# A change to a kernel

A Trainium2 kernel in Tile. Each change is traced through the code before it is run; then its result is given, and at the end why.

## The inputs

From the reference program:

~~~python
kernel_name = 'mk_cond_resid_d1_seqx_r4_586c96'
~~~

The reference program's inputs, by name, type and shape:

~~~text
x: float32 [128, 64, 1024]
cond_512: float32 [128, 128]
L0_cond_weights: float32 [4, 64, 64, 3]
L0_cond_biases: float32 [4, 64]
L0_cond_mod_w: float32 [4, 64, 128]
L0_cond_mod_b: float32 [4, 64]
~~~

## The kernel

This version passes the check below. Parts that the changes do not touch are left out, as marked.

~~~python
from contextlib import ExitStack
import concourse.bass as bass
import concourse.tile as tile
from concourse import mybir
from concourse._compat import with_exitstack
F32 = mybir.dt.float32
AF = mybir.ActivationFunctionType
ALU = mybir.AluOpType
PSUM = bass.MemoryType.PSUM
NL = 4
C = 64
K = 3
EPS = 1e-8
SCALE = 1.0 / float((C * K**2) ** 0.5)
BLUR2 = [x / 32.0 for x in (1.0, 6.0, 15.0, 20.0, 15.0, 6.0, 1.0)]
@with_exitstack
def kernel_body(
    ctx: ExitStack,
    tc: tile.TileContext,
    x: bass.AP,
    x_ends: bass.AP,
    params_s: bass.AP,
# ... lines 23 to 25 left out
):
    nc = tc.nc
    NP, P, NXC = x.shape
    B = 2 * NP
    NQ = B // 4
    HB = B // 2
    NT = 9
    T, Bo = slice(0, C), slice(C, P)
    HALF = (T, Bo)
    nc_v, nc_a, nc_g = nc.vector, nc.scalar, nc.gpsimd
    ctx.enter_context(tc.manual_schedule())
    const = ctx.enter_context(tc.tile_pool(name="const", bufs=1))
    setup = ctx.enter_context(tc.tile_pool(name="setup", bufs=2))
    wd_pool = ctx.enter_context(tc.tile_pool(name="wd_pool", bufs=4))
    s_pool = ctx.enter_context(tc.tile_pool(name="s_pool", bufs=4))
    r_pool = ctx.enter_context(tc.tile_pool(name="r_pool", bufs=2))
    wf_pool = ctx.enter_context(tc.tile_pool(name="wf_pool", bufs=3))
    tpool = ctx.enter_context(tc.tile_pool(name="tpool", bufs=2))
    mpool = ctx.enter_context(tc.tile_pool(name="mpool", bufs=1))
    gpool = ctx.enter_context(tc.tile_pool(name="gpool", bufs=1))
    ps_conv = ctx.enter_context(tc.tile_pool(name="ps_conv", bufs=2, space=PSUM))
    ps_w = ctx.enter_context(tc.tile_pool(name="ps_w", bufs=1, space=PSUM))
    ps_y = ctx.enter_context(tc.tile_pool(name="ps_y", bufs=1, space=PSUM))
    N1 = 16
    PS = C + N1 + 2 * NL
    par_s = const.tile([P, PS + 2 * C + B - N1], F32, name="par_s")
    KC = K * C
    par = const.tile([P, 8 * KC + 2 * C], F32, name="par")
# ... lines 54 to 63 left out
    def mwT(l):
        if l == 3:
            return par[:, cuts[1] - C : cuts[1]]
        at = 0 if l == 2 else PS + C * l
        return par_s[:, at : at + C]
    def styT(bs):
        at = C if bs.stop <= N1 else PS + 2 * C - N1
        return par_s[:, at + bs.start : at + bs.stop]
    def weights(at):
        return par[:, at : at + KC].rearrange("i (k o) -> i k o", k=K)
# ... lines 74 to 76 left out
    NX = 2
    PL = NXC // 3
    Xs = [const.tile([P, 2, NXC + 8], F32, name=f"X{i}") for i in range(NX)]
    for t in Xs:
        nc_g.memset(t[:, :, NXC:], 0.0)
    def load(q, planes=slice(0, 3), cs=range(2)):
        if q < NQ:
            at = slice(planes.start * PL, planes.stop * PL)
            for c in cs:
                nc.sync.dma_start(Xs[q % NX][:, c, at], x[2 * q + c, :, at])
    one = const.tile([P, 1], F32, name="one")
    eps = const.tile([P, 1], F32, name="eps")
    Z = const.tile([P, C], F32, name="Z")
    E = const.tile([P, NT, C], F32, name="E")
    idb = const.tile([P, K + 1, C], F32, name="idb")
# ... lines 92 to 97 left out
    def gate(q, c=slice(0, 2)):
        nc_v.memset(Xs[q % NX][:, c, 0:1], 0.0)
    Xe = const.tile([P, 2, HB, K], F32, name="Xe")
    def unit(pool, name):
        if pool is ps_w:
            return [pool.tile([P, 512], F32, tag=f"u{r}", name=f"{name}_{r}") for r in range(2)]
        t = pool.tile([P, 2, 512], F32, tag="u", name=name)
        return [t[:, r, :] for r in range(2)]
    NB = 342
    Y = ps_y.tile([P, 2, 512], F32, name="Y")
    def zeros_to_y(sets, n, start=True):
        for i in range(sets):
            rows = HALF[i % 2]
            for cols in HALF:
                nc.tensor.matmul(
                    Y[cols, i % 2, :n].rearrange("c (a o) -> c a o", o=32),
                    Z[rows],
                    Z[rows, None, :32].to_broadcast([C, n // 32, 32]),
                    start=start,
                    stop=True,
                    skip_group_check=not start,
                )
    sc, ssq, var, dm, nw = (
        const.tile([P, NL, B], F32, name=n) for n in ("sc", "ssq", "var", "dm", "nw")
    )
    wsq = const.tile([P, NL, K, C], F32, name="wsq")
    q2 = const.tile([P, NL, C], F32, name="q2")
    mbs = const.tile([P, NL], F32, name="mbs")
    REP = 4
    def by_layer(ps, bs):
        n = bs.stop - bs.start
        w = n if bs.start else REP * n
        return ps[:, : NL * w].rearrange("c (l b) -> c l b", l=NL)[:, :, :n]
    def product_of(ps, bs, cols, l, v):
        if bs.start:
            return by_layer(ps, bs)[cols, l], v
        n = bs.stop
        dst = ps[cols, l * REP * n : (l + 1) * REP * n]
        return dst.rearrange("c (a b) -> c a b", a=REP), v[:, None, :].to_broadcast(
            [v.shape[0], REP, n]
        )
    def mod_matmul(bs, ps, ls=range(NL)):
        for l in ls:
            for cols in HALF:
                dst, v = product_of(ps, bs, cols, l, styT(bs))
                nc.tensor.matmul(dst, mwT(l), v, start=True, stop=True)
    def mod_scale(bs, src, ls):
        m = mbs[:, ls, None].to_broadcast([P, ls.stop - ls.start, bs.stop - bs.start])
        nc_v.scalar_tensor_tensor(
            sc[:, ls, bs], by_layer(src, bs)[:, ls], SCALE, m, op0=ALU.mult, op1=ALU.add
        )
    def mod_by_layer(bs, src, dst, f):
        for l in range(NL):
            nc_a.activation(
                dst[:, l, bs], by_layer(src, bs)[:, l], f, bias=mbs[:, l : l + 1], scale=SCALE
            )
    def mod_square(bs, ls=slice(0, NL)):
        nc_v.tensor_mul(ssq[:, ls, bs], sc[:, ls, bs], sc[:, ls, bs])
    def q2_first():
        nc_v.tensor_reduce(
            q2[T, 2],
            wsq[T, 2].rearrange("i k o -> i o k"),
            axis=mybir.AxisListType.X,
            op=ALU.add,
        )
    def q2_sum(ls, eng=nc_v):
        eng.tensor_add(q2[T, ls], wsq[T, ls, 0, :], wsq[T, ls, 1, :])
        eng.tensor_add(q2[T, ls], q2[T, ls], wsq[T, ls, 2, :])
# ... lines 166 to 178 left out
    def var_root(bs, src, ls=slice(0, NL), dst=None, eng=nc_a):
        src = by_layer(src, bs)[:, ls]
        dst = dm[:, ls, bs] if dst is None else dst
        nc_a.activation(dst, src, AF.Abs_reciprocal_sqrt, bias=eps)
        if eng is nc_a:
            nc_a.activation(var[:, ls, bs], src, AF.Identity, bias=eps)
        else:
            eng.tensor_scalar(var[:, ls, bs], src, EPS, None, op0=ALU.add)
    d2 = const.tile([P, 16], F32, name="d2")
    d3 = const.tile([P, 16], F32, name="d3")
    n2 = const.tile([P, 16], F32, name="n2")
    def newton(v, y, n):
        nc_v.tensor_mul(n, y, v)
        nc_v.scalar_tensor_tensor(n, n, -0.5, y, op0=ALU.mult, op1=ALU.mult)
        nc_v.scalar_tensor_tensor(y, n, 1.5, y, op0=ALU.add, op1=ALU.mult)
    def newton_half(src, y, n):
        nc_a.activation(y, src, AF.Abs_reciprocal_sqrt, bias=eps)
        nc_v.scalar_tensor_tensor(n, src, EPS, y, op0=ALU.add, op1=ALU.mult)
        nc_v.scalar_tensor_tensor(n, n, -0.5, y, op0=ALU.mult, op1=ALU.mult)
    def first_inverse(bs, ps):
        y, n = dm[:, :, bs], nw[:, :, bs]
        newton_half(by_layer(ps, bs), y, n)
        nc_v.scalar_tensor_tensor(y, n, 1.5, y, op0=ALU.add, op1=ALU.mult)
# ... lines 202 to 214 left out
    def first_var(bs, ps):
        nc_v.tensor_scalar(var[:, :, bs], by_layer(ps, bs), EPS, None, op0=ALU.add)
    def var_newton(bs, ls=slice(0, NL)):
        newton(var[:, ls, bs], dm[:, ls, bs], nw[:, ls, bs])
    ALT, ODD, DOWN = slice(0, 4, 2), slice(1, 4, 2), (slice(3, 4), slice(1, 2))
    tA, tB, tBn, tC, t0, t3, td, tb = (
        const.tile([P, NQ, 2], F32, name=n) for n in ("tA", "tB", "tBn", "tC", "t0", "t3", "td", "tb")
    )
    def table(eng, t, bs, upper, lower, src, mul):
        qs = slice(bs.start // 4, bs.stop // 4)
        for rows, sel in ((T, upper), (Bo, lower)):
            sel = sel if isinstance(sel, tuple) else (sel,)
            n = 2 // len(sel)
            for i, s in enumerate(sel):
                v = src.rearrange("c (q s) -> c q s", s=4)[rows, :, s]
                dst = t[rows, qs, n * i : n * (i + 1)]
# ... lines 231 to 235 left out
    def table_A(bs, d):
        table(nc_v, tA, bs, slice(0, 4, 3), slice(1, 3), sc[:, 3, bs], d)
    def table_B(bs, eng=nc_g):
        table(eng, tB, bs, ALT, DOWN, sc[:, 2, bs], sc[:, 1, bs])
    def table_Bn(bs):
        qs = slice(bs.start // 4, bs.stop // 4)
        nc_g.tensor_scalar_mul(tBn[:, qs], tB[:, qs], -1.0)
    def table_0(bs):
        table(nc_g, t0, bs, ALT, ODD, sc[:, 0, bs], 1.0)
    def table_C(bs, eng=nc_g):
        table(eng, tC, bs, slice(0, 2), slice(2, 4), dm[:, 1, bs], dm[:, 0, bs])
    def table_3(bs):
        table(nc_g, t3, bs, ALT, ODD, dm[:, 3, bs], var[:, 3, bs])
        table(nc_g, td, bs, slice(0, 2), slice(2, 4), dm[:, 3, bs], 1.0)
    def table_b(bs):
        table(nc_g, tb, bs, slice(0, 2), slice(2, 4), oc[:, bs], 1.0)
    def blur_scale(ks):
        for i in ks:
            nc_v.tensor_scalar(idb[:, i], idn, BLUR2[i], None, op0=ALU.mult)
    def blur_matmul(ps, ks):
# ... lines 256 to 260 left out
        for k in ks:
            for r, rows in enumerate(HALF):
                b, i, j, lo = plan[r][k]
                for cols in HALF:
# ... lines 265 to 272 left out
    def blur_copy(ps):
        for r, i, j, at in ((0, 0, 4, 0), (1, 4, 8, 0), (0, 8, 9, 4)):
            nc_a.copy(E[:, i:j].rearrange("c e i -> c (e i)"), ps[r][:, C * at : C * (at + j - i)])
# ... lines 276 to 278 left out
    def scaled_copy(eng, dst, src, f):
        if eng is nc_a:
            nc_a.activation(dst, src, AF.Copy, scale=f)
        else:
            eng.tensor_scalar(dst, src, f, None, op0=ALU.mult)
    w3x = const.tile([P, 5, C], F32, name="w3x")
    w2n = const.tile([P, 5, C], F32, name="w2n")
    def split_weights():
        nc_g.tensor_copy(w3x[:, :K], w3)
        nc_g.tensor_scalar_mul(w2n[:, :K], woi[2], -1.0)
        for t, src in ((w3x, w3), (w2n, woi[2])):
            nc_g.tensor_add(t[:, K:], src[:, : K - 1], src[:, 1:])
    DIRECT = 3
    def scale3(q, engs=(nc_a, nc_a)):
        wd = []
        src = w3 if q < DIRECT else w3x
        n = src.shape[1]
        for j in range(2):
            t = wd_pool.tile([P, 5, C], F32, tag="wd", name=f"wd{q}_{j}")
            scaled_copy(engs[j], t[:, :n], src, tA[:, q, j : j + 1])
            wd.append(t)
        chain[q] = wd
    def tap_matmul(ps, wd, at, n, weight, taps, first=False, last=False):
        for r, rows in enumerate(HALF):
            for c, cols in enumerate(HALF):
                nc.tensor.matmul(
                    ps[r][cols, at * C : (at + n) * C],
                    weight[rows],
                    wd[c if r == 0 else 1 - c][rows, taps],
                    start=first,
                    stop=last,
                    skip_group_check=True,
                )
    def s_tiles(q):
        t = s_pool.tile([P, 2, 8, C], F32, tag="S", name=f"S{q}")
        return [t[:, r] for r in range(2)], t
    def flat(t):
        return t.rearrange("c a o -> c (a o)")
    EVEN = slice(0, K, 2)
    def stage1(q, pool=None, engs=(nc_a, nc_a), between=None):
        wd = chain[q]
        ps = unit(pool or ps_w, f"psS{q}")
        for k, (at, at1) in enumerate(((0, 3), (3, 1), (1, 4))):
            tap_matmul(ps, wd, at, 2, woi[2][:, k, :], EVEN, first=k == 0)
            tap_matmul(ps, wd, at1, 1, woi[2][:, k, :], slice(1, 2), last=k == K - 1)
# ... lines 324 to 330 left out
    def stage1_a(q, ps=None):
        ps = ps or unit(ps_w, f"psS{q}")
        wd = chain[q]
        tap_matmul(ps, wd, 2, 2, w2n[:, 0, :], EVEN, first=True)
        tap_matmul(ps, wd, 3, 2, w2n[:, 2, :], EVEN)
        tap_matmul(ps, wd, 1, 1, w2n[:, 1, :], slice(1, 2))
        st, t = s_tiles(q)
        for r in range(2):
            scaled_copy(nc_a, flat(st[r][:, :4]), ps[r][:, C : 5 * C], tBn[:, q, r : r + 1])
        chain[q] = wd, ps, st, t
    def stage1_b(q):
        wd, ps, st, t = chain[q]
        tap_matmul(ps, wd, 2, 1, w2n[:, 3, :], slice(3, 4))
        tap_matmul(ps, wd, 4, 1, w2n[:, 4, :], slice(4, 5), last=True)
        for r in range(2):
            p1 = st[r][:, 0:1, :].to_broadcast([P, 2, C])
            sums = ps[r][:, 2 * C : 6 * C].rearrange("c (a b o) -> c a b o", a=2, b=2)[:, :, 0]
            nc_v.scalar_tensor_tensor(
                st[r][:, 4:6, :], sums, tB[:, q, r : r + 1], p1, op0=ALU.mult, op1=ALU.subtract
            )
        nc_g.tensor_add(t[:, :, 2], t[:, :, 2], t[:, :, 0])
        chain[q] = st
        whole[q] = t
# ... lines 354 to 356 left out
    def tap_differences():
        d = Ed[:, :4].rearrange("c (a b) o -> c a b o", a=2)
        for b in range(2):
            nc_g.tensor_sub(d[:, :, b], E[:, 4 * b : 4 * b + 5 : 4], E[:, 2:7:4])
        nc_g.tensor_sub(Ed[:, 4:], E[:, 3:8:4], E[:, 5:6].to_broadcast([P, 2, C]))
    def share_sums(q):
        t = whole[q]
        nc_v.tensor_add(t[:, :, 6:8], t[:, :, 1:5:3], t[:, :, 2:6:3])
    def chain_matmul(dst, weight, st, slots, last=False):
        for r, rows in enumerate(HALF):
            for c, cols in enumerate(HALF):
                nc.tensor.matmul(
                    dst[r][cols],
                    weight[rows],
                    st[c if r == 0 else 1 - c][rows, slots, :],
                    start=False,
                    stop=last,
                    skip_group_check=True,
                )
    def share(q, ps):
        at = [NB + 4 + i * C for i in range(3)]
        p12, p34 = ([b[:, i:j] for b in ps] for i, j in zip(at, at[1:]))
        chain_matmul(p12, E[:, 2], chain[q], slice(6, 7))
        chain_matmul(p34, E[:, 6], chain[q], slice(6, 7))
        chain_matmul(p34, E[:, 5], chain[q], slice(7, 8), True)
        shared_ps[q] = [b[:, at[0] : at[2]] for b in ps]
    def share_copy(q):
        ps = unit(ps_w, f"psR{q}")
        for r in range(2):
            src = shared_ps[q][r].rearrange("c (a o) -> c a o", a=2)
            nc_a.copy(
                ps[r][:, C : 5 * C].rearrange("c (a b o) -> c a b o", a=2, b=2),
                src[:, :, None, :].to_broadcast([P, 2, 2, C]),
            )
        shared_ps[q] = ps
    def stage2_rest(q):
        ps = shared_ps.pop(q)
        block = lambda i, n=1: [b[:, i * C : (i + n) * C] for b in ps]
        apart = [b[:, : 4 * C].rearrange("c (a b o) -> c a b o", a=2, b=2)[:, :, 0] for b in ps]
# ... lines 396 to 410 left out
        )
        for n, (dst, weight, slots) in enumerate(plan):
            chain_matmul(dst, weight, chain[q], slots, n == len(plan) - 1)
        return ps
    def stage2(q, pool=None, engs=(nc_a, nc_a), between=None):
        if q in shared_ps:
            ps = stage2_rest(q)
        else:
            ps = opened.pop(q, None)
            taps = range(9) if ps is None else range(3, 9)
            ps = stage2_taps(q, taps, ps or unit(pool or ps_w, f"psR{q}"))
        if between:
            between()
        t = r_pool.tile([P, 2, 9, C], F32, tag="R", name=f"R{q}")
# ... lines 425 to 429 left out
    def stage2_taps(q, taps, ps):
        st = chain[q]
        for n in taps:
# ... lines 433 to 435 left out
            else:
                a, lo, m = slice(4, 6), (e + 3) // 2, 2
            for r, rows in enumerate(HALF):
                for c, cols in enumerate(HALF):
                    src = st[c if r == 0 else 1 - c]
                    nc.tensor.matmul(
# ... lines 442 to 449 left out
    TAPS = slice(3, 9, 2), slice(4, 9, 2), slice(0, 3)
    def tap(kind, g):
        return range(9)[TAPS[kind]][g]
    def new_w(q):
        Wq[q] = (
            wf_pool.tile([P, 9, 2, C], F32, tag="Wf", name=f"Wf{q}"),
            wf_pool.tile([P, 3, K, 2, C], F32, tag="H", name=f"H{q}"),
        )
    def tap_shares():
        nc_g.tensor_sub(Wd[:, 0], woi[0][:, 0, :], woi[0][:, 1, :])
        nc_g.tensor_sub(Wd[:, 1], w0s[1][:, 2, :], w0s[1][:, 1, :])
    def blocks(ps, at):
        return [b.rearrange("c (a o) -> c a o", o=C)[:, at, :] for b in ps]
    def same_row(dst, weight, t, slots, first=False, last=False):
        for r, rows in enumerate(HALF):
            for c, cols in enumerate(HALF):
                nc.tensor.matmul(
                    dst[r][cols],
                    weight[rows],
                    t[rows, c, slots, :],
                    start=first,
                    stop=last,
                    skip_group_check=True,
                )
    def stage3_out(q, ps, at, n, engs=(nc_a, nc_a)):
        W = Wq[q][0]
        for r in range(2):
            src = ps[r][:, : n * C].rearrange("c (a o) -> c a o", o=C)
            scaled_copy(engs[r], W[:, at : at + n, r], src, t0[:, q, r : r + 1])
    def r_sums(q, eng):
        t = chain[q]
        eng.tensor_add(t[:, :, 7:9], t[:, :, 2:6:3], t[:, :, 3:7:3])
    shared_w = {}
    def stage3_b(q, ps):
        new_w(q)
        t = chain[q]
        plan = (
            (slice(0, 3), w0s[2][:, 2, :], slice(0, 7, 3)),
            (slice(0, 2), w0s[2][:, 1, :], slice(1, 5, 3)),
            (slice(0, 2), w0s[2][:, 0, :], slice(2, 6, 3)),
            (slice(3, 4), w0s[0][:, 0, :], slice(0, 1)),
            (slice(4, 5), w0s[1][:, 0, :], slice(1, 2)),
            (slice(4, 5), w0s[1][:, 1, :], slice(0, 1)),
            (slice(5, 7), w0s[0][:, 1, :], slice(7, 9)),
        )
        for i, (at, weight, slots) in enumerate(plan):
            same_row(blocks(ps, at), weight, t, slots, i == 0, i == len(plan) - 1)
        pw = shared_w[q] = unit(ps_w, f"psW{q}")
        src = blocks(ps, slice(5, 7))
        for i, f in enumerate((1.0, 1.0 / 3.0)):
            for dst, v in zip(blocks(pw, slice(i, i + 3, 2)), src):
                scaled_copy(nc_a, dst, v, f)
        stage3_out(q, ps, 0, 5)
    def stage3_a(q):
        t, pw = chain[q], shared_w.pop(q)
        plan = (
            (slice(0, 3, 2), Wd[:, 0], slice(3, 7, 3)),
            (slice(0, 3, 2), w0s[0][:, 2, :], slice(1, 5, 3)),
            (slice(1, 4, 2), Wd[:, 1], slice(2, 6, 3)),
            (slice(1, 2), w0s[1][:, 0, :], slice(4, 5)),
        )
        for i, (at, weight, slots) in enumerate(plan):
            same_row(blocks(pw, at), weight, t, slots, last=i == len(plan) - 1)
        stage3_out(q, pw, 5, 4)
    def stage3(q, part, pool=None, engs=(nc_a, nc_a)):
        t = chain[q]
        ps = unit(pool or ps_w, f"psW{q}_{part}")
        if part == 0:
            new_w(q)
        kinds = ((0, 1), (2,))[part]
        n = 0
        for i, kind in enumerate(kinds):
            for k in range(K):
                gs = [g for g in range(K) if 0 <= K * g + kind - k < 7]
                lo, m = gs[0], len(gs)
                first = K * lo + kind - k
                n += 1
                step = len(kinds)
                at = slice(i + step * lo, i + step * (lo + m - 1) + 1, step)
                same_row(
                    blocks(ps, at),
                    w0s[kind][:, k, :],
                    t,
                    slice(first, first + K * (m - 1) + 1, K),
                    n == 1,
                    n == K * len(kinds),
                )
        stage3_out(q, ps, *((3, 6), (0, 3))[part], engs)
        return ps
    def residual(q):
        W = Wq[q][0]
        for r in range(2):
            v = W[:, tap(1, 1), r, :]
            nc_v.scalar_tensor_tensor(v, idn3, t3[:, q, r : r + 1], v, op0=ALU.mult, op1=ALU.add)
    def sum_of(out, x, f, y, op=ALU.add):
        nc_v.scalar_tensor_tensor(out, x, f, y, op0=ALU.mult, op1=op)
    def taps(q):
        W, H_ = Wq[q]
        merged = (*(W[:, i] for i in TAPS), *(H_[:, i] for i in range(3)))
        return [t.rearrange("c g r o -> c g (r o)") for t in merged]
    def combine_a(q):
        chain.pop(q)
        a, b, c, h1, h2, h3 = taps(q)
        sum_of(h1, c, -2.0, a)
        residual(q)
        sum_of(h3, h1, 1.0 / 6.0, b)
    def combine_b(q, steps=range(3)):
        a, b, c, h1, h2, h3 = taps(q)
        plan = (h2, c, -0.5, a), (h1, b, -3.0, h2, ALU.subtract), (h2, h2, -1.0 / 3.0, b)
        for i in steps:
            sum_of(*plan[i])
    NJ = NB + 2
    Ts = {}
    Gs = {}
    A = {}
    SLOT = {0: ("T04", 0), 4: ("T04", 1), 1: ("T12", 0), 2: ("T12", 1), 3: ("T3", 0)}
    BOTH_PAIRS = slice(0, 2)
    PAIR = slice(0, 1), slice(1, 2)
    def plane(buf, i, pairs=BOTH_PAIRS):
        at = PL * (2 - i) if i < 3 else PL * 2 + 1
        return buf[:, pairs, at : at + NJ]
    def t_tile(q, tag):
        if (q, tag) not in Ts:
            Ts[q, tag] = tpool.tile([P, 2, 1 + (tag != "T3"), PL], F32, tag=tag, name=f"{tag}_{q}")
        return Ts[q, tag]
    def g_tile(q):
        if q not in Gs:
            Gs[q] = gpool.tile([P, 2, NXC + 8], F32, tag="G", name=f"G{q}")
        return Xs[q % NX], Gs[q]
    def in3(q, pairs=BOTH_PAIRS):
        if q < NQ:
            X, t = Xs[q % NX], t_tile(q, "T3")
            sum_of(t[:, pairs, 0, :NJ], plane(X, 3, pairs), 1.0, plane(X, 1, pairs), ALU.subtract)
    def in_g01(q, pairs=BOTH_PAIRS):
        if q < NQ:
            X, g = g_tile(q)
            n = 2 * PL + 1
            a, b = X[:, pairs, :n], X[:, pairs, PL : PL + n]
            sum_of(g[:, pairs, PL : PL + n], a, 0.5, b, ALU.subtract)
    def in_g2(q, pairs=BOTH_PAIRS):
        if q < NQ:
            X, g = g_tile(q)
            sum_of(plane(g, 2, pairs), plane(X, 3, pairs), 0.5, plane(X, 2, pairs), ALU.subtract)
    def in1(q, eng):
        if q < NQ:
            t, g = t_tile(q, "T12"), Gs[q]
            eng.tensor_add(t[:, :, 0, :NJ], plane(g, 2), plane(g, 1))
    def in2(q, eng):
        if q < NQ:
            t, g = t_tile(q, "T12"), Gs[q]
            eng.tensor_sub(t[:, :, 1, :NJ], plane(g, 2), plane(g, 1))
    def in04(q, pairs=BOTH_PAIRS):
        if q < NQ:
            t, g = t_tile(q, "T04"), Gs[q]
            a, b = g[:, pairs, :NJ], g[:, pairs, 2 * PL : 2 * PL + NJ]
            both = lambda v, step: bass.AP(
                v.tensor, v.offset, [*(list(d) for d in v.ap[:-1]), [step, 2], [1, NJ]]
            )
            nc_v.tensor_sub(t[:, pairs, :, :NJ], both(a, PL), both(b, 1))
    PIECES = {(0, 3): 12, (0, 1): 12, (0, 2): 12, (1, 3): 8}
    def in_halves(q, m):
        return PIECES.get((q, m), 0)
    ALL, HALVES = (slice(0, NB),), (slice(0, NB // 2), slice(NB // 2, NB))
    def product(q, m, ps, groups=range(K), alone=False):
        W, H_ = Wq[q]
        tag, i = SLOT[m]
        for g in groups:
            for s, rows in enumerate(HALF):
                for c, cols in enumerate(HALF):
                    if m in (0, 4):
                        w = W[rows, tap(m // 2, g), c, :]
                    else:
                        w = H_[rows, m - 1, g, c, :]
                    for at in HALVES if 4 * g + 2 * s + c < in_halves(q, m) else ALL:
                        nc.tensor.matmul(
                            ps[s][cols, at],
                            w,
                            Ts[q, tag][rows, c, i, g + at.start : g + at.stop],
                            start=(g == at.start == 0 and (m == 3 or alone)),
                            stop=(g == K - 1),
                            skip_group_check=True,
                        )
    def m_tile(tag, q, bufs=1):
        return mpool.tile([P, 2, NB], F32, tag=tag, name=f"{tag}_{q}", bufs=bufs)
    m3c, y1w = {}, {}
    def parts(q):
        if isinstance(A[q], list):
            return [(slice(s, s + 1), A[q][s][:, None, :NB]) for s in range(2)]
        return [(slice(0, 2), A[q][:, :, :NB])]
    def banks(q):
        return A[q] if isinstance(A[q], list) else [A[q][:, s] for s in range(2)]
    Y_banks = [Y[:, s] for s in range(2)]
    def open_a(q):
        A[q] = ps_conv.tile([P, 2, 512], F32, tag="u", name=f"psA{q}")
        return banks(q)
    def conv3(q, pool=None):
        if pool:
            A[q] = unit(pool, f"psA{q}")
        elif q not in A:
            open_a(q)
        product(q, 3, banks(q))
    def copy_m3(q):
        m3c[q] = m_tile("m3", q)
        for s, a in parts(q):
            nc_a.copy(m3c[q][:, s], a)
    def conv1(q, *groups):
        product(q, 1, banks(q), groups or range(K))
    def sum1(q):
        y1w[q] = m_tile("y1", q, 2)
        for s, a in parts(q):
            sum_of(y1w[q][:, s], a, 2.0, m3c[q][:, s])
    def conv2(q, *groups):
        product(q, 2, banks(q), groups or range(K))
    def sum2(q, steps=(0, 1)):
        if 0 in steps:
            m3 = m3c.pop(q)
            for s, a in enumerate(banks(q)):
                sum_of(Y[:, s, :NB], m3[:, s], 3.0, a[:, :NB])
        for s, a in parts(q) if 1 in steps else ():
            nc_v.tensor_sub(y1w[q][:, s], y1w[q][:, s], a)
    def conv4(q, *groups):
        product(q, 4, Y_banks, groups or range(K))
    def conv0(q, *groups):
        product(q, 0, banks(q), groups)
    NO = NB + 2
    o_tiles = [const.tile([P, 2, K, NO], F32, name=f"o{i}") for i in range(2)]
    for t in o_tiles:
        nc_g.memset(t[:, :, :, NB:], 0.0)
    os = [t[:, :, :, :NB] for t in o_tiles] * (NQ // 2)
    def output(q, i, s, eng=nc_a):
        d3, add = td[:, q, s : s + 1], tb[:, q, s : s + 1]
        src = (banks(q)[s][:, :NB], y1w[q][:, s], Y[:, s, :NB])[i]
        dst = os[q][:, s, i]
        if eng is nc_a:
            nc_a.activation(dst, src, AF.Identity, bias=add, scale=d3)
        else:
            eng.tensor_scalar(dst, src, d3, add, op0=ALU.mult, op1=ALU.add)
    def store(q, s, planes=slice(0, K), queue=nc.sync):
        queue.dma_start(
            out[q, :, s, planes.start * NO : planes.stop * NO],
            o_tiles[q % 2][:, s, planes].rearrange("c i j -> c (i j)"),
        )
    raw = const.tile([P, 512], F32, name="raw")
    a1, b1s, c0f, c2f, Da, oc = (
        const.tile([P, B], F32, name=n) for n in ("a1", "b1s", "c0f", "c2f", "Da", "oc")
    )
    wsum = const.tile([P, 3, C], F32, name="wsum")
    cc = [const.tile([P, B], F32, name=f"cc{l}") for l in range(2)]
    def weight_sums(*layers):
        for i in layers:
            w = (woi[1], wio[2], wio[3])[i]
            nc_g.tensor_add(wsum[:, i, :], w[:, 0, :], w[:, 1, :])
            nc_g.tensor_add(wsum[:, i, :], wsum[:, i, :], w[:, 2, :])
    w0s = [woi[0]] + [const.tile([P, K, C], F32, name=f"w0s{i}") for i in range(2)]
    idn3 = const.tile([P, C], F32, name="idn3")
    def scaled_weights():
        for t, f in zip(w0s[1:], (1.0 / 3.0, -2.0)):
            nc_g.tensor_scalar_mul(t, woi[0], f)
        nc_g.tensor_scalar_mul(idn3, idn, 1.0 / 3.0)
    def vector_a1(bs):
        nc_g.tensor_mul(a1[:, bs], sc[:, 2, bs], sc[:, 1, bs])
    def vector_Da(bs):
        nc_g.tensor_mul(Da[:, bs], sc[:, 3, bs], dm[:, 2, bs])
    def with_bias(dst, v, l, bs):
        n = bs.stop - bs.start
        nc_g.tensor_mul(dst[:, bs], v[:, bs], bb[:, l : l + 1].to_broadcast([P, n]))
    def vector_c0(bs):
        with_bias(c0f, dm[:, 1], 0, bs)
    def vector_b1(bs):
        with_bias(b1s, sc[:, 2], 1, bs)
    def vector_c2(bs):
        with_bias(c2f, sc[:, 3], 2, bs)
    def const_matmul(l, bs, ps):
        src = c0f if l == 0 else cc[l - 1]
        for cols in HALF:
            nc.tensor.matmul(
                ps[cols, : bs.stop - bs.start], wsum[T, l, :], src[T, bs], start=True, stop=True
            )
    def const_of(l, bs):
        n = bs.stop - bs.start
        at = NB + 4 + l * n
        return Y[:, 0, at : at + n]
    def var_of(bs):
        return Y[:, 0, NB + 4 + 3 * (bs.stop - bs.start) :]
    def const_first(l, bs):
        src = c0f if l == 0 else cc[l - 1]
        for cols in HALF:
            nc.tensor.matmul(
                const_of(l, bs)[cols],
                wsum[T, l, :],
                src[T, bs],
                start=False,
                stop=True,
                skip_group_check=True,
            )
    def const_rest(l, bs, src):
        src = src[:, : bs.stop - bs.start]
        if l == 2:
            nc_v.tensor_mul(oc[:, bs], src, dm[:, 3, bs])
            nc_v.tensor_scalar(oc[:, bs], oc[:, bs], bb[:, 3:4], None, op0=ALU.add)
        else:
            add, f = ((b1s, 2.0), (c2f, 1.0))[l]
            nc_v.tensor_mul(cc[l][:, bs], src, (a1, Da)[l][:, bs])
            nc_v.scalar_tensor_tensor(
                cc[l][:, bs], add[:, bs], f, cc[l][:, bs], op0=ALU.mult, op1=ALU.add
            )
    Xm = const.tile([P, 2, HB, K], F32, name="Xm")
    s0h, a1h, b1h, c1h = (const.tile([P, NQ, 2], F32, name=n) for n in ("s0h", "a1h", "b1h", "c1h"))
    a0r, c0r, Dar, c2r = (const.tile([P, 2, HB], F32, name=n) for n in ("a0r", "c0r", "Dar", "c2r"))
    g1 = const.tile([P, 6, C], F32, name="g1")
    Ye = const.tile([P, 2, HB, 4], F32, name="Ye")
    Ue = const.tile([P, 2, HB, 6], F32, name="Ue")
    Ve = const.tile([P, 2, HB, 6], F32, name="Ve")
    We = const.tile([P, 2, HB, 6], F32, name="We")
    Oe = const.tile([P, HB, 2, K], F32, name="Oe")
    Oc = const.tile([P, HB, 2, K], F32, name="Oc")
    def zeros():
        for t in (Ve, We):
            nc_g.memset(t[:, :, :, 5:6], 0.0)
        nc_g.memset(g1, 0.0)
    def of_half(t, src):
        table(nc_g, t, slice(0, B), slice(0, 2), slice(2, 4), src, 1.0)
    def by_half(v):
        return v.rearrange("c (q h r) -> c h q r", h=2, r=2)
    def quads(t):
        return t.rearrange("c h (q r) -> c h q r", r=2)
    def spread(t, n):
        return t[:, :, :, None].to_broadcast([P, 2, HB, n])
    def both_ends(t):
        return t.rearrange("c q r -> c (q r)")[:, None, :].to_broadcast([P, 2, HB])
    def end_tables(i):
        if i == 0:
            of_half(s0h, sc[:, 0])
            nc_g.tensor_mul(quads(a0r), by_half(dm[:, 1]), by_half(dm[:, 0]))
            nc_g.tensor_copy(quads(c0r), by_half(c0f))
        if i == 1:
            of_half(a1h, a1)
            of_half(b1h, b1s)
        if i == 2:
            of_half(c1h, cc[0])
            nc_g.tensor_copy(quads(Dar), by_half(Da))
            nc_g.tensor_copy(quads(c2r), by_half(c2f))
    def blurred(g, src, k1, k3, part):
        for b, f in list(enumerate((k1, k3, k3, k1)))[2 * part : 2 * part + 2]:
            dst = g[:, b : b + K, :]
            nc_v.scalar_tensor_tensor(dst, src, f, dst, op0=ALU.mult, op1=ALU.add)
    def setup_x():
        nc_v.tensor_tensor(Xm, Xe, spread(both_ends(s0h), K), op=ALU.mult)
    def setup1(part):
        blurred(g1, woi[1], 0.25, 0.75, part)
    def ends_matmul(ps, n, moving, plan):
        for i, (weight, src, dst) in enumerate(plan):
            for r, rows in enumerate(HALF):
                for c, cols in enumerate(HALF):
                    out_ = ps[r][cols, : HB * n].rearrange("c (b j) -> c b j", j=n)
                    d = dst(r) if callable(dst) else dst
# ... lines 806 to 813 left out
    def in_psum(t, n):
        return t[:, :, : HB * n].rearrange("c h (b j) -> c h b j", j=n)
    def mirrored(w, i, by):
        return lambda r, c: w[:, (i, K - 1 - i)[(r, c)[by]], :]
    def ends0(ps):
        w = [mirrored(wio[0], i, 1) for i in range(K)]
        ends_matmul(
            ps,
            K,
            Xm,
            (
                (w[2], slice(0, 3), slice(0, 3)),
                (w[1], slice(0, 2), slice(1, 3)),
                (w[0], slice(0, 1), slice(2, 3)),
            ),
        )
    def rest0(t):
        nc_v.tensor_tensor(Ye[:, :, :, 1:], in_psum(t, K), spread(a0r, K), op=ALU.mult)
    def add0():
        nc_v.tensor_tensor(Ye[:, :, :, 0], Ye[:, :, :, 1], c0r, op=ALU.add)
# ... lines 834 to 848 left out
    def rest1(t):
        nc_v.tensor_tensor(Ue, in_psum(t, 6), spread(both_ends(a1h), 6), op=ALU.mult)
    def rest1_outer():
        dst = Ue[:, :, :, :K]
        nc_v.tensor_tensor(dst, dst, spread(both_ends(c1h), K), op=ALU.add)
    def rest1_inner():
        dst = Ue[:, :, :, 5]
        nc_v.tensor_tensor(dst, dst, both_ends(c1h), op=ALU.add)
        dst = Ue[:, :, :, 3]
        nc_v.scalar_tensor_tensor(dst, both_ends(b1h), 0.25, dst, op0=ALU.mult, op1=ALU.add)
# ... lines 859 to 871 left out
    def rest2(t):
        nc_v.tensor_tensor(Ve[:, :, :, :5], in_psum(t, 5), spread(Dar, 5), op=ALU.mult)
    def add2():
        dst = Ve[:, :, :, :2]
        nc_v.tensor_tensor(dst, dst, spread(c2r, 2), op=ALU.add)
    def blur_side(s, part):
        src, dst = ((Ve, We), (We, Ve), (Ve, We))[part]
        nc_v.tensor_tensor(dst[:, s, :, :5], src[:, s, :, :5], src[:, s, :, 1:], op=ALU.add)
# ... lines 880 to 892 left out
    def rest3(t):
        scale = td.rearrange("c q r -> c (q r)")[:, :, None].to_broadcast([P, HB, K])
        for e in range(2):
            nc_v.scalar_tensor_tensor(
                Oe[:, :, e], in_psum(t, K)[:, e], 0.125, scale, op0=ALU.mult, op1=ALU.mult
            )
    def edges(q, planes):
        o = os[q].rearrange("c r i j -> c r j i")
        at, step = ((0, NB - 1), (0, NB - 2))[planes.start > 0]
        return o[:, :, at : step + 1 : step, planes], 2 * q
    LATER_ENDS = NQ - 7
    def correct(q, planes, eng=nc_g):
        src, b = edges(q, planes)
        at = slice(b, b + 2)
        if eng is nc_a:
            eng.copy(Oc[:, at, :, planes], src)
        else:
            eng.tensor_sub(Oc[:, at, :, planes], src, Oe[:, at, :, planes])
    def gather(q):
        for planes in (slice(1, K), slice(0, 1)):
            correct(q, planes, nc_a if q < LATER_ENDS else nc_g)
    def correct_all(n):
        nc_v.tensor_sub(Oc[:, : 2 * n], Oc[:, : 2 * n], Oe[:, : 2 * n])
        store_ends(0, n)
    def store_ends(i, j, queue=nc.sync):
        at = slice(12 * i, 12 * j)
        queue.dma_start(out_ends[:, at], Oc.rearrange("c b e j -> c (b e j)")[:, at])
    PART = slice(0, 16), slice(16, 32), slice(32, B)
    pm = [unit(ps_conv, f"psM{i}") for i in range(2)]
    BOTH = nc_a, nc_v
    LATER = slice(PART[0].stop, B)
# ... lines 924 to 964 left out
    weight_sums(0)
    stage1(0, None, BOTH, lambda: mod_matmul(LATER, pm[1][1], (0, 1)))
    q2_sum(L01)
    opened[0] = stage2_taps(0, range(3), unit(ps_w, "psR0"))
    var_matmul(first, pm[0][1], (0, 1, 3))
    scale3(1)
    first_inverse(first, pm[0][1])
    table_C(first, nc_v)
    scale3(2)
    first_var(first, pm[0][1])
    stage2(0, None, BOTH)
    in_g01(0, PAIR[0])
    mod_matmul(LATER, pm[1][1], (2, 3))
    nc_a.copy(raw[:, :n_later], pm[1][1][:, :n_later])
    for of in (vector_c0, vector_a1, vector_b1, table_3, vector_Da, vector_c2):
        of(first)
    weight_sums(1, 2)
    stage1(1, ps_conv)
    in_g01(0, PAIR[1])
    in3(0)
    stage3(0, 0, None, BOTH)
    stage3(0, 1, ps_conv, BOTH)
    const_first(0, first)
    stage1(2)
    combine_a(0)
    gate(1)
    load(1)
    const_rest(0, first, const_of(0, first))
    in_g2(0)
    split_weights()
    in1(0, nc_v)
    combine_b(0)
    in2(0, nc_v)
    stage2(1, ps_conv)
    conv3(0)
    copy_m3(0)
    const_first(1, first)
    const_rest(1, first, const_of(1, first))
    stage3(1, 0)
    mod_by_layer(LATER, raw, sc, AF.Identity)
    conv1(0)
    const_first(2, first)
    sum1(0)
    in04(0)
    gate(NX)
    load(NX)
    in3(1)
    const_rest(2, first, const_of(2, first))
    table_b(first)
    for of in (table_B, vector_a1, table_0, vector_b1, vector_c2):
        of(PART[1])
    table_Bn(slice(0, PART[1].stop))
    stage3(1, 1, ps_conv)
    mod_by_layer(LATER, raw, ssq, AF.Square)
    scale3(3)
    opened[2] = stage2_taps(2, range(3), unit(ps_w, "psR2"))
    conv2(0)
    REST = PART[2]
    SLOTS = {9: (ends0, rest0), 10: (ends1, rest1), 12: (ends2, rest2), 23: (ends3, rest3)}
    def high(n):
        return Y[:, 1, NB + 4 : NB + 4 + n]
    SMALL = {
        1: (0, PART[1]),
        2: (1, PART[1]),
        3: (2, PART[1]),
        4: (0, REST),
        5: (1, REST),
        6: (2, REST),
    }
    def small(q):
        l, bs = SMALL[q]
        dst = high(bs.stop - bs.start)
        src = c0f if l == 0 else cc[l - 1]
        for cols in HALF:
            nc.tensor.matmul(
                dst[cols], wsum[T, l, :], src[T, bs], start=False, stop=True, skip_group_check=True
            )
    def small_rest(q):
        l, bs = SMALL[q]
        const_rest(l, bs, high(bs.stop - bs.start))
    def layers(i, j):
        return REST, slice(i, j)
    EXTRA = {
        (1, 1): lambda: (small_rest(1), tap_shares()),
        (2, 1): lambda: (small_rest(2), var_root(REST, Y[:, 0])),
        (2, 2): lambda: (table_B(REST), table_Bn(REST), vector_a1(REST)),
        (3, 0): lambda: (var_newton(*layers(2, 3)), var_newton(*layers(0, 2))),
        (3, 1): lambda: (table_A(REST, dm[:, 2, REST]), small_rest(3)),
        (3, 2): lambda: (
            table_b(PART[1]),
            table_0(REST),
            vector_b1(REST),
            vector_c0(REST),
        ),
    }
    times = const.tile([P, 3, 2], F32, name="times")
    def last_factors():
        for i, f in enumerate((2.0, -1.0, 3.0)):
            nc_g.tensor_scalar_mul(times[:, i], td[:, NQ - 1], f)
    TABLES = {
        4: lambda: (table_C(REST), vector_c2(REST), vector_Da(REST), tap_differences()),
        5: lambda: table_3(REST),
        6: zeros,
        7: last_factors,
        8: lambda: (end_tables(0), end_tables(1)),
        9: lambda: end_tables(2),
    }
    SIDE = {
        4: lambda: var_newton(*layers(3, 4)),
        5: lambda: small_rest(4),
        6: lambda: small_rest(5),
        7: lambda: (small_rest(6), table_b(REST)),
        8: lambda: setup1(0),
        9: setup_x,
        10: lambda: (add0(), setup1(1)),
        11: rest1_outer,
        12: rest1_inner,
        13: add2,
        14: lambda: (blur_side(0, 0), blur_side(1, 0)),
        15: lambda: (blur_side(0, 1), blur_side(1, 1)),
        16: lambda: (blur_side(0, 2), blur_side(1, 2)),
        NQ - 6: lambda: correct_all(LATER_ENDS),
    }
    def extra(*at):
        EXTRA.get(at, lambda: None)()
    def side(work, q):
        work.get(q, lambda: None)()
    AHEAD = 3
    FIRST = AHEAD + 1
    def sharing(q):
        return FIRST < q < NQ - 4
    def late(q):
        return q < NQ - 2
    def outputs(q, i):
        for r in range(2):
            output(q, i, r)
            if late(q):
                store(q, r, slice(i, i + 1))
    def early_turn(q):
        n, c, s = q + 1, q + 2, q + 3 + (q >= AHEAD)
        twice = q == AHEAD
        if q == 1:
            nc.sync.dma_start(Xe, x_ends)
        stage2(c)
        sum2(q)
        if q == 0:
            in_g01(n)
        if q == 1:
            in_g2(n)
            load(n + NX)
        combine_a(n)
        combine_b(n, range(2 if q == 0 else 3))
        if q == 0:
            in_g2(n)
            load(n + NX)
        conv4(q)
        if q == 0:
            var_matmul(PART[1], var_of(PART[1]), start=False)
            var_root(PART[1], var_of(PART[1]))
            in1(n, nc_v)
            in2(n, nc_v)
            combine_b(n, (2,))
            var_newton(PART[1])
            table_A(PART[1], dm[:, 2, PART[1]])
            for of in (table_C, vector_c0):
                of(PART[1])
        if q == 1:
            in1(n, nc_v)
            in2(n, nc_v)
        for i in range(2):
            output(q, 2, i)
        if late(q):
            for i in range(2):
                store(q, i, slice(2, K))
        stage3(c, 0)
        conv3(n)
        copy_m3(n)
        extra(q, 0)
        if q in SMALL:
            l, bs = SMALL[q]
            nc_v.memset(high(bs.stop - bs.start), 0.0)
        if q:
            in04(n)
        in3(c)
        if q > 1:
            in_g01(c)
        stage3(c, 1)
        conv0(q, 0)
        if q in SMALL:
            small(q)
        if q == 2:
            var_matmul(REST, Y[:, 0], start=(0,))
        conv1(n, 0)
        if twice:
            stage1(s - 1)
        else:
            stage1_a(s)
        conv1(n, 1, 2)
        outputs(q, 1)
        if q > 1:
            in_g2(c)
            if q < AHEAD:
                load(c + NX)
        extra(q, 1)
        sum1(n)
        if q == 0:
            in04(n)
        if q == 1:
            in_g01(c)
        conv0(q, 1)
        if twice:
            stage1_a(s)
        else:
            stage1_b(s)
        if q == 0:
            table_3(PART[1])
            vector_Da(PART[1])
        conv0(q, 2)
        for i in range(2):
            output(q, 0, i)
        gather(q)
        conv2(n, 0)
        if twice:
            stage1_b(s)
        if q == 0:
            in_g01(c)
        if q == 1:
            in_g2(c)
            load(c + NX)
        if q:
            in1(c, nc_g)
            in2(c, nc_g)
        extra(q, 2)
        scale3(s + 1)
        if q == AHEAD - 1:
            scale3(s + 2)
        conv2(n, 1, 2)
        for i in range(2):
            store(q, i, slice(0, 1 if late(q) else K))
    def turn_of(q):
        n, c, s = q + 1, q + 2, q + 4
        entry = q == FIRST
        stage2(c)
        if entry:
            sum2(q)
            conv4(q)
            combine_a(n)
            r_sums(c, nc_v)
        else:
            if q - 1 in SLOTS:
                SLOTS[q - 1][0](banks(q - 1))
            conv2(q)
            r_sums(c, nc_g)
            if q - 1 in SLOTS:
                SLOTS[q - 1][1](A[q - 1])
            sum2(q)
            in2(n, nc_g)
        side(TABLES, q)
        for i in range(3):
            load(c + 1, slice(i, i + 1))
        stage3_b(c, open_a(n))
        if entry:
            conv0(q, 0, 1)
        else:
            combine_a(n)
            conv4(q)
        stage3_a(c)
        combine_b(n)
        conv3(n)
        if entry:
            copy_m3(n)
            stage1_a(s)
        outputs(q, 2)
        if not entry:
            if s < NQ:
                stage1_a(s)
            copy_m3(n)
        in04(n, PAIR[1] if s == NQ else BOTH_PAIRS)
        if sharing(q):
            share_sums(c + 1)
        in_g2(c)
        side(SIDE, q)
        if q in SMALL:
            l, bs = SMALL[q]
            nc_v.memset(high(bs.stop - bs.start), 0.0)
        conv0(q, *((2,) if entry else range(K)))
        if entry:
            conv1(n, 0, 1)
        outputs(q, 1)
        if s < NQ:
            stage1_b(s)
        in_g01(c)
        if sharing(q):
            share(c + 1, banks(q))
            share_copy(c + 1)
        outputs(q, 0)
        if q < LATER_ENDS:
            gather(q)
        conv1(n, *((2,) if entry else range(K)))
        if q in SMALL:
            small(q)
        if s == NQ:
            in3(c)
        sum1(n)
        if s < NQ:
            in3(c)
        if q > LATER_ENDS:
            gather(q - 1)
        if s == NQ - 1:
            in04(c, PAIR[0])
        if s == NQ:
            in04(c)
        in1(c, nc_g)
        if s + 1 < NQ:
            scale3(s + 1)
    for q in range(FIRST):
        early_turn(q)
    for q in range(FIRST, NQ - 3):
        turn_of(q)
    q, n, c = NQ - 3, NQ - 2, NQ - 1
    stage2(c)
    conv2(q)
    in2(n, nc_g)
    stage3(c, 0)
    sum2(q, (0,))
    combine_a(n)
    sum2(q, (1,))
    conv4(q)
    combine_b(n)
    conv3(n)
    outputs(q, 2)
    copy_m3(n)
    in3(c)
    in_g01(c)
    in_g2(c)
    stage3(c, 1)
    conv0(q, 0)
    conv1(n)
    outputs(q, 1)
    sum1(n)
    combine_a(c)
    combine_b(c, (0,))
    conv0(q, 1, 2)
    outputs(q, 0)
    for i in range(2):
        gather(q - i)
    conv2(n)
    sum2(n, (0,))
    combine_b(c, (1,))
    in1(c, nc_v)
    sum2(n, (1,))
    combine_b(c, (2,))
    in2(c, nc_v)
    q, n = NQ - 2, NQ - 1
    conv3(n, ps_w)
    copy_m3(n)
    m1, m3, y1 = m_tile("m1", n), m3c[n], m_tile("y1", n, 2)
    o = os[n]
    add, one_td = tb[:, n], td[:, n]
    two_td, minus_td, three_td = (times[:, i] for i in range(3))
    psA = banks(n)
    col = lambda t, i: t[:, i : i + 1]
    def plus(i, out, src, f, y):
        nc_v.scalar_tensor_tensor(out, src[i][:, :NB], col(f, i), y, op0=ALU.mult, op1=ALU.add)
    def scaled(out, src, f, i):
        nc_a.activation(out, src, AF.Identity, bias=col(add, i), scale=col(f, i))
    for i in range(2):
        scaled(m1[:, i], m3[:, i], one_td, i)
    conv4(q)
    for p in (1, 2):
        for i in range(2):
            output(q, p, i)
            store(q, i, slice(p, p + 1))
    conv1(n)
    in04(n, PAIR[0])
    for i in range(2):
        plus(i, y1[:, i], psA, two_td, m1[:, i])
        scaled(m3[:, i], m3[:, i], three_td, i)
    in04(n, PAIR[1])
    correct(q, slice(1, K))
    conv0(q, *range(K))
    for i in range(2):
        output(q, 0, i)
        store(q, i, slice(0, 1))
    correct(q, slice(0, 1))
    conv2(n)
    q, y1w[n] = n, y1
    for i in range(2):
        plus(i, o[:, i, 1], psA, minus_td, y1[:, i])
        j = 1 - i
        nc_a.activation(m1[:, j], psA[j][:, :NB], AF.Copy, scale=col(one_td, j))
        store(q, i, slice(1, 2))
    nc_v.tensor_add(m3, m3, m1)
    product(q, 4, Y_banks, alone=True)
    for i in range(2):
        plus(i, o[:, i, 2], Y_banks, one_td, m3[:, i])
        store(q, i, slice(2, K))
    correct(q, slice(1, K), nc_v)
    conv0(q, *range(K))
    for i, (eng, queue) in enumerate(zip(BOTH, (nc_a, nc.sync))):
        output(q, 0, i, eng)
        store(q, i, slice(0, 1), queue)
    correct(q, slice(0, 1), nc_v)
    store_ends(LATER_ENDS, NQ)
def kernel(x, cond_512, L0_cond_weights, L0_cond_biases, L0_cond_mod_w, L0_cond_mod_b):
    import numpy as np
    import concourse.bacc as bacc
    from concourse.bass_utils import run_bass_kernel_spmd
    x, cond, wts, bs, mw, mb = (
        np.asarray(a)
        for a in (x, cond_512, L0_cond_weights, L0_cond_biases, L0_cond_mod_w, L0_cond_mod_b)
    )
    B, _, L = x.shape
    ends = np.stack([x[:, :, :3], x[:, :, : L - 4 : -1]])
    ends = ends.reshape(2, B // 4, 2, 2, C, 3).transpose(2, 4, 0, 1, 3, 5)
    NBL = 171
    PL = 2 * NBL + 2
    pad = np.pad(x, ((0, 0), (0, 0), (4, 3 * PL - 4 - L)))
    planes = pad.reshape(B, C, PL, 3).transpose(0, 1, 3, 2)[:, :, ::-1]
    twice = lambda a: np.concatenate([a, a], 0)
    flat = lambda a: a.reshape(C, -1)
    mod = mw.transpose(2, 0, 1)
    by_in, by_out = wts.transpose(0, 2, 3, 1), wts.transpose(0, 1, 3, 2)
    ins = {
        "x": planes.reshape(B // 2, 2 * C, 3 * PL),
        "x_ends": ends.reshape(2 * C, 2, B // 2, 3),
        "params_s": np.concatenate(
            [
                mod[:, 2],
                cond.T[:, :16],
                twice(mb.T),
                twice(bs.T),
                mod[:, 0],
                mod[:, 1],
                cond.T[:, 16:],
            ],
            1,
        ),
        "params": np.concatenate(
            [
                w if len(w) == 2 * C else twice(flat(w))
                for w in (
                    by_in[2],
                    by_in[1][:, ::-1],
                    np.eye(C, dtype=np.float32),
                    mod[:, 3],
                    by_in[3],
                    by_out[2],
                    by_in[0],
                    by_in[1],
                    by_out[0],
                    by_out[1],
                )
            ],
            1,
        ),
    }
    nc = bacc.Bacc("TRN2", target_bir_lowering=False, num_devices=1)
    arrays, args = {}, []
    for name, a in ins.items():
        a = np.ascontiguousarray(a)
        arrays[f"in_{name}"] = a
        args.append(
            nc.dram_tensor(f"in_{name}", a.shape, mybir.dt.from_np(a.dtype), kind="ExternalInput").ap()
        )
    for i, shape in enumerate(([B // 4, 2 * C, 2, 3 * PL], [2 * C, B * 3])):
        args.append(nc.dram_tensor(f"out_{i}", shape, F32, kind="ExternalOutput").ap())
    with tile.TileContext(nc) as tc:
        kernel_body(tc, *args)
    r = run_bass_kernel_spmd(nc, [arrays], core_ids=[0])
    rows, sides = (np.asarray(r.results[0][f"out_{i}"]) for i in range(2))
    rows = rows.reshape(B // 4, 2, C, 2, 3, PL)
    rows = rows.transpose(0, 1, 3, 2, 5, 4).reshape(B, C, 3 * PL)[:, :, :L]
# ... lines 1438 to 1440 left out
~~~

## The check

Each version is built for the chip and then run in the instruction-level simulator with its race detector on. The run must end, and the outputs must be finite and agree with the reference within bounds. A version can fail by a data race, a semaphore race, a deadlock, NaN or inf, wrong values, a read of memory that it has not written, or a refusal by the build. The simulator fills memory that was never written with NaN and refuses most reads of bytes that still belong to an earlier tile. Tile gives a tile its slot at its first write; tiles of one tag take their slots in the order in which the code first writes them, while other ready work may be reordered; a deadlock over slots is found when the kernel is built.

## Change 1, to the kernel above

~~~diff
--- before.py
+++ after.py
@@ -579,7 +579,7 @@
     def in3(q, pairs=BOTH_PAIRS):
         if q < NQ:
             X, t = Xs[q % NX], t_tile(q, "T3")
-            sum_of(t[:, pairs, 0, :NJ], plane(X, 3, pairs), 1.0, plane(X, 1, pairs), ALU.subtract)
+            nc_v.tensor_sub(t[:, pairs, 0, :NJ], plane(X, 3, pairs), plane(X, 1, pairs))
     def in_g01(q, pairs=BOTH_PAIRS):
         if q < NQ:
             X, g = g_tile(q)
@@ -606,9 +606,9 @@
                 v.tensor, v.offset, [*(list(d) for d in v.ap[:-1]), [step, 2], [1, NJ]]
             )
             nc_v.tensor_sub(t[:, pairs, :, :NJ], both(a, PL), both(b, 1))
-    PIECES = {(0, 3): 12, (0, 1): 12, (0, 2): 12, (1, 3): 8}
+    FIRST_HALVES = {(0, 3): 12}
     def in_halves(q, m):
-        return PIECES.get((q, m), 0)
+        return FIRST_HALVES.get((q, m), 0)
     ALL, HALVES = (slice(0, NB),), (slice(0, NB // 2), slice(NB // 2, NB))
     def product(q, m, ps, groups=range(K), alone=False):
         W, H_ = Wq[q]
@@ -662,9 +662,7 @@
         product(q, 2, banks(q), groups or range(K))
     def sum2(q, steps=(0, 1)):
         if 0 in steps:
-            m3 = m3c.pop(q)
-            for s, a in enumerate(banks(q)):
-                sum_of(Y[:, s, :NB], m3[:, s], 3.0, a[:, :NB])
+            sum_of(Y[:, :, :NB], m3c.pop(q), 3.0, A[q][:, :, :NB])
         for s, a in parts(q) if 1 in steps else ():
             nc_v.tensor_sub(y1w[q][:, s], y1w[q][:, s], a)
     def conv4(q, *groups):
@@ -1092,7 +1090,7 @@
     AHEAD = 3
     FIRST = AHEAD + 1
     def sharing(q):
-        return FIRST < q < NQ - 4
+        return FIRST <= q < NQ - 4
     def late(q):
         return q < NQ - 2
     def outputs(q, i):
@@ -1249,7 +1247,7 @@
             nc_v.memset(high(bs.stop - bs.start), 0.0)
         conv0(q, *((2,) if entry else range(K)))
         if entry:
-            conv1(n, 0, 1)
+            conv1(n, 0)
         outputs(q, 1)
         if s < NQ:
             stage1_b(s)
@@ -1260,7 +1258,7 @@
         outputs(q, 0)
         if q < LATER_ENDS:
             gather(q)
-        conv1(n, *((2,) if entry else range(K)))
+        conv1(n, *((1, 2) if entry else range(K)))
         if q in SMALL:
             small(q)
         if s == NQ:
@@ -1298,13 +1296,12 @@
     in_g01(c)
     in_g2(c)
     stage3(c, 1)
-    conv0(q, 0)
     conv1(n)
     outputs(q, 1)
     sum1(n)
     combine_a(c)
     combine_b(c, (0,))
-    conv0(q, 1, 2)
+    conv0(q, *range(K))
     outputs(q, 0)
     for i in range(2):
         gather(q - i)
~~~

### Trace

**Step 1. The diff, hunk by hunk.**
- `in3`: a `scalar_tensor_tensor` (x·1.0 − y) becomes `nc_v.tensor_sub`. It touches X, read in planes 3 and 1, and tile T3.
- `PIECES` becomes `FIRST_HALVES = {(0, 3): 12}`. The products (0,1), (0,2) and (1,3) now issue 342-column matmuls instead of 171-column halves, into A[0] and A[1].
- `sum2`, step 0: two per-bank instructions become one over both banks of Y and of A[q].
- `sharing`: q = FIRST = 4 is now included. This touches S7 slots 6:8, A[4] columns 346:474 and a new `psR7` in ps_w.
- Turn 4: `conv1(n, 0, 1)` / `(2,)` becomes `(0)` / `(1, 2)`, on A[5].
- Tail, q = NQ−3: `conv0(q, 0)` moves down to join groups 1 and 2, on A[NQ−3].

**Step 2. `in3`.** The new line computes `plane(X, 3, pairs)` minus `plane(X, 1, pairs)`, which is the old (3)·1.0 − (1). All operands are fp32 in SBUF across all 128 partitions, so both inputs start in the same quadrant. Output and inputs are [P, pairs, 344]. Same engine, same place in the order; values are equal.

**Step 3. Unsplit products.** The flag is `start=(g == at.start == 0 and (m == 3 or alone))`. Does dropping the halves lose or repeat a clear?
- For (1,3), g=0, `at` = 0:342: start is true once per (s, c), on bank s and the column quadrants of c. The earlier form started on 0:171 and let 171:342 overwrite on clear bits. The same columns get written.
- For (0,1) and (0,2), start is false and conv3(0) has set bits on 0:342, so both forms add.
- Rows read are `g + at.start : g + at.stop`, at most 2+342 = 344 = NJ, which the `in*` writers cover with `:NJ`.
- 342 fp32 is 1368 bytes, inside a 2 KiB bank.
- (0,3) keeps 12, and 4g+2s+c never exceeds 11, so all of it stays split.

No fault here.

**Step 4. `sum2` over two banks.** `sum_of(Y[:, :, :NB], m3c.pop(q), 3.0, A[q][:, :, :NB])`. Is A[q] ever a list? Only `conv3(n, ps_w)` makes a list, for n = NQ−1. Calls of `sum2` reach q = NQ−2 in the tail, whose A came from `conv3(n)` through `open_a`, a [P,2,512] tile.

Shapes: Y slice [P,2,342], m3 tile [P,2,342], A slice [P,2,342]. Only one tensor input is PSUM; the Trainium skill says a second one would be read as zeros, but m3 is in SBUF. The output is fp32, so 4-byte writes. A read across both banks already appears in `sum1` through `parts`.

Ordering: the write to Y must follow `output(q-1, 2, ·)` and the `const_of`/`high` reads; the access history carries this for the larger region as it did for two smaller ones. In PE order `conv2(q)` precedes and `conv4(q)` follows, so a wait on both banks closes no cycle. The pop happens once per q, since `steps=(1,)` does not pop.

**Step 5. Sharing at q = 4: who wrote the inputs?** c = 6, so the index is 7. In early_turn(3), s = 3+3+1 = 7 and `twice` holds: `stage1(6)`, then `stage1_a(7)`, then `stage1_b(7)`, which ends with `chain[q] = st` and `whole[q] = t`. So `whole[7]` exists before turn 4.

`share_sums(7)` reads slots 1,4 and 2,5. Slots 0:4 come from `stage1_a`, 4:6 from `stage1_b`, and slot 2 is adjusted by the Pool add; all precede in code. It writes 6:8, within the 8 allocated. `scale3(7)` ran in early_turn(2) (`scale3(s + 2)`, s=5) with `w3x`, five taps, as stage1_b needs. tBn for q=7 is covered by `table_Bn(slice(0, PART[1].stop))`, quads 0 to 7.

E is complete long before. `Ed` is filled by `tap_differences()` in TABLES[4], issued in turn 4; the first `stage2_rest` now runs in turn 5, still afterwards.

**Step 6. Bits under `share(7, banks(4))`.** These matmuls have start=False at columns 346:410 and 410:474 of A[4]. Are the bits clear? A[4] was opened by `conv3(4)` in early_turn(3); its g=0 matmuls start on each bank and both column halves, which clears the whole 2 KiB bank on those quadrants. After that, conv1(4), conv2(4) and conv0(4) write only 0:342. So the first matmul on each 64-column block overwrites, and E[:,5] with slot 7 adds to p34. For turn 5 the same state is reached by `conv3(5)` in turn 4, after `stage3_b` used the bank. Column 474 is below 512.

Is A[4] still held? `outputs(4, 0)` comes after share, so the tile is live.

**Step 7. `share_copy(7)` and `stage2_rest(7)`.** psR7 takes the single ps_w slots u0/u1. The preceding holder is psS8: `stage1_a(8)` in the entry branch, finished by `stage1_b(8)` before share. Could a different holder leave wrong bits? stage1_a starts at blocks 2,3, then 3,4, then 1; stage1_b adds 2 and 4. Bits set are blocks 1 to 4, exactly `C : 5 * C`, where the ScalarE copy puts its data. Since ScalarE writes leave bits alone, later matmuls add there and overwrite elsewhere.

No other ps_w tile is first written before turn 5's opening `stage2(7)`, which finds `7 in shared_ps`. Part of stage2_rest and stage2 is left out; the visible parts of stage2_rest carry no condition on q. psW6 was finished by `stage3_a(6)` before psS8. `opened` holds only 0 and 2.

Queues: DVE issues share_sums before stage1_b(8); PE issues share after it; ACT copies, then `outputs(4, 0)`. Each wait points backward in code, so no slot cycle appears.

S7's last reader stays stage2(7) in turn 5, so s_pool's four slots turn over as before.

**Step 8. `conv1` regrouping.** n = 5: group 0, then 1 and 2, every group exactly once, before `sum1(5)`. `copy_m3(5)` precedes both pieces. stop falls on g=2 only. Unpacking `(1, 2)` gives a tuple of groups. Sum order is unchanged.

**Step 9. Tail `conv0`.** For q = NQ−3, all three groups now follow `conv1(n)`, `outputs(q, 1)`, `sum1(n)` and the combines. Does a reader of A[q] come between? `outputs(q, 1)` reads `y1w`, and `sum1(n)` reads A[n]. `outputs(q, 0)`, which reads A[q], still follows.

Does any tile get replaced before the later read? W[q] is held with n and c: three wf_pool slots. T04_q is replaced only by `in04(NQ-1, ...)`, issued much later. A for NQ−1 uses ps_w. conv1(n) needs nothing from conv0(q), so moving it on the PE queue makes no cycle. `sum2(q, (0,))` and `(1,)` read A[q] earlier, before m0 is added.

**Step 10. Weighing.** Every hunk keeps its values and its order of dependence. The riskiest new access is the sharing at turn 4: A[4] columns above 346 without start, and the copy into psR7. The first is closed by `conv3(4)`'s start flags, the second by psS8 being the last ps_w user with bits on blocks 1 to 4. The left-out lines of stage2_rest leave a small remainder. The forecast is that the version passes.

Verdict before the run: it passes the check (chance of passing: 93 in 100).

### Result

The version passed the check.

## Why change 1 passed

A near version read memory that it had not written, or went out of bounds:

~~~text
RuntimeError: Attempt to read data for psum tensor psR31_0_8466 (id: 230) accessed memory that's potentially conflicting with
  - psW30_0_8370 (line 103, id: 228)
~~~

From that version to this one:

~~~diff
--- before.py
+++ after.py
@@ -607,5 +607,5 @@
             )
             nc_v.tensor_sub(t[:, pairs, :, :NJ], both(a, PL), both(b, 1))
-    FIRST_HALVES = {(0, 3): 12, (0, 1): 12, (0, 2): 12, (1, 3): 8}
+    FIRST_HALVES = {(0, 3): 12}
     def in_halves(q, m):
         return FIRST_HALVES.get((q, m), 0)
@@ -1091,5 +1091,5 @@
     FIRST = AHEAD + 1
     def sharing(q):
-        return FIRST <= q < NQ - 3
+        return FIRST <= q < NQ - 4
     def late(q):
         return q < NQ - 2
~~~

The weakest place is `share_copy`. Its ScalarE copy fills `ps[r][:, C : 5 * C]` of a new ps_w tile, and the later chain matmuls carry `start=False`. The Trainium skill states the deciding rule: a matmul without first_mm adds where has_written is set and overwrites where it is clear, and ScalarE writes do not change the bits. The preceding ps_w holder must therefore leave bits on blocks 1 to 4 only.

`stage1_a(s)` does this. Its `first=True` clears the banks, and with `stage1_b` it writes exactly blocks 1 to 4. It runs when `s < NQ`, that is q < NQ - 4, which is the bound in `return FIRST <= q < NQ - 4`. At the new lower end, q = 4, psS8 supplies the state and `whole[7]` exists. At the upper end, the last sharing turn still has psS(NQ−1).

The near version allowed q = NQ - 4. There psR31 is q + 3, so q = 28 and NQ = 32; s = 32 and no stage1 runs. The preceding holder is psW30, whose `stage3_a` matmuls carry no start, so they clear nothing and leave bits set on at least blocks 0 to 3. psR31's copy leaves block 0 unwritten, so a `stage2_rest` matmul there would add onto psW30's data. That is the conflict the message names; the block is likely, since its plan is partly left out.

The trace in hindsight. The forecast was right. Step 7 decided it: psS8's bits were listed as blocks 1 to 4, "exactly `C : 5 * C`", and recount gives 2,3 then 3,4 then 1, then 2 and 4. Step 6 closed the shared columns 346 to 474.



Step 7 rested partly on the left-out plan of `stage2_rest`, and said so; the result settles that doubt for q = 4 in the simulator. The trace tested only the new lower end of `sharing`; the unchanged upper end, where `s < NQ` supplies the clear, was not walked. No run on a chip is shown.

To carry over. When a change widens the range of turns that seed a PSUM tile by a ScalarE copy and then accumulate with `start=False`, check for each end turn which matmul last cleared and set that slot's bits.
